# A change to a kernel

A Trainium2 kernel in raw Bass. Each change is traced through the code before it is run; then its result is given, and at the end why.

## The inputs

From the reference program:

~~~python
kernel_name = 'mk_macaron_d1_jaxref_r8_5de910'
_drawn_inputs = setup_inputs
def setup_inputs(seed: int=0):
    np.random.seed(seed)
    _w = jnp.asarray
    def _L0_attn_setup():
        import jax, jax.numpy as jnp
        import numpy as np
        BATCH, SEQ, D_MODEL, STATE_DIM = (8, 256, 128, 128)
        def _cayley_circulant_eigenvalues(a_params, n):
            half_n = n // 2
            a_full = jnp.zeros((n,), dtype=a_params.dtype)
            a_full = a_full.at[1:half_n].set(a_params[:half_n - 1])
            a_full = a_full.at[half_n + 1:].set(-a_params[:half_n - 1][::-1])
            omega = jnp.fft.fft(a_full).imag
            w2 = omega * omega
            denom = 1.0 + w2
            return ((1.0 - w2) / denom + 1j * (-2.0 * omega / denom)).astype(jnp.complex64)
        key = jax.random.key(seed)
        k1, k2, k3, k4 = jax.random.split(key, 4)
        u = jax.random.normal(k1, (BATCH, SEQ, D_MODEL), dtype=jnp.float32)
        a_params = jax.random.normal(k2, (STATE_DIM // 2,), dtype=jnp.float32) * 0.1
        B_w = jax.random.normal(k3, (STATE_DIM, D_MODEL), dtype=jnp.float32) / np.sqrt(D_MODEL).astype(np.float32)
        C_w = jax.random.normal(k4, (D_MODEL, STATE_DIM), dtype=jnp.float32) / np.sqrt(STATE_DIM).astype(np.float32)
        D = jnp.zeros((D_MODEL,), dtype=jnp.float32)
        return {'u': u, 'a_params': a_params, 'B_w': B_w, 'C_w': C_w, 'D': D}
    _L0_attn_in = _L0_attn_setup()
    def _L0_ffn_setup():
        import jax, jax.numpy as jnp
        import numpy as np
        B, S, D = (4, 256, 128)
        E = 8
        F = 512
        T = B * S
        CAP = 160
        key = jax.random.key(seed)
        k1, k2, k3, k4 = jax.random.split(key, 4)
        inputs = jax.random.normal(k1, (B, S, D), dtype=jnp.float32)
        gate_w = jax.random.normal(k2, (D, E), dtype=jnp.float32) / np.sqrt(D)
        w1 = jax.random.normal(k3, (E, D, F), dtype=jnp.float32) / np.sqrt(D)
        w2 = jax.random.normal(k4, (E, F, D), dtype=jnp.float32) / np.sqrt(F)
        return {'inputs': inputs, 'gate_w': gate_w, 'w1': w1, 'w2': w2}
    _L0_ffn_in = _L0_ffn_setup()
    _d = {'L0_attn_u': _L0_attn_in['u'], 'L0_attn_a_params': _L0_attn_in['a_params'], 'L0_attn_B_w': _L0_attn_in['B_w'], 'L0_attn_C_w': _L0_attn_in['C_w'], 'L0_attn_D': _L0_attn_in['D'], 'L0_ffn_gate_w': _L0_ffn_in['gate_w'], 'L0_ffn_w1': _L0_ffn_in['w1'], 'L0_ffn_w2': _L0_ffn_in['w2']}
    _x0 = _d['L0_attn_u']
    _d['L0_attn_u'] = jax.random.normal(jax.random.fold_in(jax.random.key(seed), 1), (8, 512, 128), dtype=_x0.dtype)
    del _x0
    return _d
def setup_inputs(seed=0):
    import zlib
    import numpy as np
    out = dict(_drawn_inputs(seed))
    spreads = {'L0_attn_D': (0.0, 0.8)}
    factors = {}
    for name, (base, spread) in spreads.items():
        noise = np.random.default_rng([zlib.crc32(name.encode()), seed]).standard_normal(out[name].shape)
        drawn = base * np.exp(spread * noise) if base else spread * noise
        out[name] = jnp.asarray(drawn.astype(out[name].dtype))
    for name, factor in factors.items():
        out[name] = (out[name] * factor).astype(out[name].dtype)
    return out
~~~

## The kernel

This version passes the check below. Parts that the changes do not touch are left out, as marked.

~~~python
import concourse.bass as bass
from concourse import mybir
from contextlib import ExitStack
def macaron_moe_ssm_kernel(nc, x_in, x_turned, a_params, b_w, c_w, c_w_turned, d_skip, gate_w, w1, w2,
                           const_center, const_early, const_late, out):
    F32, F16, BF16, I16, I32, U32 = (mybir.dt.float32, mybir.dt.float16, mybir.dt.bfloat16, mybir.dt.int16,
                                     mybir.dt.int32, mybir.dt.uint32)
    ALU, ACT, AX = mybir.AluOpType, mybir.ActivationFunctionType, mybir.AxisListType.X
    NB, SEQ, D = x_in.shape
    E, _, F = w1.shape
    P = 128
    T = NB * SEQ
    TB = SEQ // P
    NG = SEQ // TB
    PITCH = D + E
    NT = T // P
    CAP = 160
    SLOTS = E * CAP
    NS = SLOTS // P
    FC = F // P
    HC = FC // 2
# ... lines 22 to 31 stand in the diff
    ctx = ExitStack()
    with ctx:
        def sb(name, shape, dt=F32):
            return ctx.enter_context(nc.sbuf_tensor(name, shape, dt))
        def sem(name):
            return ctx.enter_context(nc.semaphore(name))
        pair = [ctx.enter_context(nc.psum_tensor(f"pair{i}", [P, 1024], F32)) for i in range(4)]
        bank = [pair[i // 2][:, (i % 2) * 512:(i % 2 + 1) * 512] for i in range(8)]
# ... lines 40 to 42 left out
        at = [0]
        def part(n):
            at[0] += n
# ... lines 46 to 52 stand in the diff
        after_bf = sb("after_bf", [P, P], BF16)
        rev_bf = sb("rev_bf", [P, E], BF16)
        token_half = sb("token_half", [P, NT], F16)
        strip_no = sb("strip_no", [P, NSTRIP, NT], I16)
        place_no = sb("place_no", [P, SW, NT], I16)
        warm_in = sb("warm_in", [P, SEQ], BF16)
        ones_bf = sb("ones_bf", [P, P], BF16)
        restart = [[sb(f"restart{n}_{k}", [P, E, (b1 - b0) * TB], BF16) for k, (b0, b1) in enumerate(PIECES[n])]
# ... lines 61 to 63 left out
        bw = sb("bw", [P, D])
        cw = sb("cw", [P, P])
        cwT = sb("cwT", [P, D + E])
        dsk = sb("dsk", [P, 1])
        gate = sb("gate", [P, E])
        gate_c = sb("gate_c", [P, Q])
        w1s = sb("w1s", [P, E, F])
# ... lines 71 to 77 stand in the diff
        is_top = sb("is_top", [P, NT, E], BF16)
        key = sb("key", [P, NT, E], BF16)
        top_key = sb("top_key", [P, NT])
        chosen = [[sb(f"chosen{n}_{k}", [P, E, (b1 - b0) * TB], BF16) for k, (b0, b1) in enumerate(PIECES[n])]
                  for n in range(2)]
        counted = [[sb(f"counted{n}_{k}", [P, E, (b1 - b0) * TB], BF16) for k, (b0, b1) in enumerate(PIECES[n])]
                   for n in range(2)]
        own_count = sb("own_count", [P, E, NT])
        count = sb("count", [P, NT])
# ... lines 87 to 92 stand in the diff
        hot_tok = sb("hot_tok", [P, NSTRIP, NT], F16)
        unfilled = sb("unfilled", [SW, NSTRIP])
        below = sb("below", [SW, NSTRIP])
        tok_low = sb("tok_low", [SW, NSTRIP])
# ... lines 97 to 102 stand in the diff
        gsd = sb("gsd", [P, NS])
        table_load = sb("table_load", [P, 2])
        grs = sb("grs", [P, NS])
        lg = sb("lg", [P, NS, E])
        lgx = sb("lgx", [P, NS])
        pe_ = sb("prob_e", [P, NS, E])
        psm = sb("prob_sum", [P, NS])
        prc = sb("prob_rc", [P, NS])
        gscale = sb("gscale", [P, NS])
# ... lines 112 to 117 left out
        ct = sb("ct", [P, NG + 1])
        st = sb("st", [P, NG + 1])
# ... lines 120 to 129 left out
        lgs = sb("lgs", [P, NT, E])
# ... lines 131 to 133 left out
        ssd = sb("ssd", [P, 4, TB])
        srs = sb("srs", [P, 2, TB])
# ... lines 136 to 142 stand in the diff
        zc = sb("zc", [P, NG])
# ... lines 144 to 149 stand in the diff
            return rows[b * SEQ:(b + 1) * SEQ, :].rearrange("(p c) d -> p c d", c=TB)
        warm_set, eps_set, place_set, d_center = sem("warm_set"), sem("eps_set"), sem("place_set"), sem("d_center")
        d_early, d_late, d_gate, d_par, d_bw, d_cw, d_cwT, d_dsk = (
            sem(f"d_{n}") for n in ("early", "late", "gate", "par", "bw", "cw", "cwT", "dsk"))
        d_w1 = [sem(f"d_w1_{i}") for i in range(2)]
        d_w2 = [sem(f"d_w2_{i}") for i in range(2)]
        d_xt = [sem(f"d_xt{b}") for b in range(NB)]
        d_x1 = [sem(f"d_x1_{b}") for b in range(NB)]
# ... lines 158 to 163 stand in the diff
        cg_ps, cg_sb, bh_ps, x0_sb, gh_ps, gg_sb = (sem(n) for n in ("cg_ps", "cg_sb", "bh_ps", "x0_sb", "gh_ps",
                                                                      "gg_sb"))
        xj_r, vt_ps, vt_sb, k_ps, k_sb, k0_sb, gate_parts, out_table, turns = (
            sem(n) for n in ("xj_r", "vt_ps", "vt_sb", "k_ps", "k_sb", "k0_sb", "gate_parts", "out_table", "turns"))
        logits = sem("logits")
# ... lines 169 to 190 stand in the diff
        def y_of(b):
            return y_pair(b)[:, :, E:E + 2 * PITCH].rearrange("p h (r c) -> p h r c", c=PITCH)
        def experts_before(j):
            return -(-(j + 1) * P // CAP)
        def tiles_before(e):
            return -(-(e + 1) * CAP // P)
        def steps(text):
            return [(word[0], int(word[1])) for word in text.split()]
        pe_steps = steps("i0 x1 i1 x2 u0 i2 d0 i3 u1 i4 l0 l1 u2 i5 d1 i6 i7 l2 l3 l4 l5 u3 i8 i9 d2 l6 l7 l8 l9 "
# ... lines 200 to 205 left out
        def _(sp):
            sp.dma_start(center[:, :], const_center).then_inc(d_center, 16)
            for b in range(NB):
                sp.dma_start(xt[:, b * SEQ:(b + 1) * SEQ], x_turned[:, b * SEQ:(b + 1) * SEQ]).then_inc(d_xt[b], 16)
            sp.dma_start(bw[:, :], b_w).then_inc(d_bw, 16)
            sp.dma_start(cw[:, :], c_w).then_inc(d_cw, 16)
            sp.dma_start(cwT[:, 0:D], c_w_turned).then_inc(d_cwT, 16)
            sp.dma_start(cl[:, :], const_late).then_inc(d_late, 16)
            for i in range(2):
                h = slice(i * E // 2, (i + 1) * E // 2)
                sp.dma_start(w1s[:, h, :], w1[h].rearrange("e d f -> d e f")).then_inc(d_w1[i], 16)
# ... lines 217 to 229 stand in the diff
        def _(pool):
            links = [0]
            def link(ins):
                links[0] += 1
                ins.then_inc(pool_chain, 1)
                pool.wait_ge(pool_chain, links[0])
# ... lines 236 to 241 left out
            nc.gpsimd.tensor_copy(rev_bf[:, :], rev)
            nc.gpsimd.tensor_copy(before_bf[:, :], before_p)
            nc.gpsimd.tensor_copy(after_bf[:, :], after_p)
            nc.gpsimd.tensor_copy(ident_bf[:, :], ident).then_inc(pool_set, 1)
# ... lines 246 to 288 stand in the diff
            act.dma_start(gate[:, :], gate_w).then_inc(d_gate, 16)
            act.dma_start(ce[:, :], const_early).then_inc(d_early, 16)
# ... lines 291 to 295 left out
            nc.scalar.copy(place_no[:, :, :], iota_place.unsqueeze(2).broadcast_to([P, SW, NT])).then_inc(place_set, 1)
            for k, (b0, b1) in enumerate(TURNED):
                rows = (b1 - b0) * Q
                act.wait_ge(lgT_ps, k + 1)
                nc.scalar.copy(lgT[0:rows, k, :], bank[2 + k][0:rows, :]).then_inc(lgT_sb, 1)
            act.wait_ge(cg_ps, 1)
            nc.scalar.copy(cwT[:, D:D + E], bank[4][:, 0:E]).then_inc(cg_sb, 1)
            act.wait_ge(bh_ps, 1)
            nc.scalar.copy(xj[:, 0, :], bank[6][:, 0:D]).then_inc(x0_sb, 1)
            act.wait_ge(gh_ps, 1)
            nc.scalar.copy(gg[:, :, :], bank[4][:, 0:2 * PITCH].rearrange("p (k c) -> p k c", k=2)).then_inc(gg_sb, 1)
            def copy_w1(e):
                act.wait_ge(w1c_ps, e + 1)
                nc.scalar.copy(w1s[:, e, :], bank[e % 2][:, :]).then_inc(w1c_sb, 1)
# ... lines 310 to 312 left out
            nc.scalar.copy(vt[:, :, :], bank[5][:, :].rearrange("p (j f) -> p j f", j=TB)).then_inc(vt_sb, 1)
            act.wait_ge(k_ps, 1)
            nc.scalar.copy(tab[:, E + PITCH:E + 2 * PITCH], bank[4][:, PITCH:2 * PITCH])
            nc.scalar.copy(tab[:, E + 2 * PITCH:E + 4 * PITCH], bank[6][:, 0:2 * PITCH]).then_inc(k_sb, 1)
            for e in range(E // 2, E):
                copy_w1(e)
            def slots(n):
                def slot_in(j):
                    act.wait_ge(slotT_ps, n * NS + j + 1)
# ... lines 322 to 331 left out
                for kind, i in act_steps:
                    if kind == "i":
                        slot_in(i)
                    elif kind == "g":
                        act.wait_ge(rated, n * NS + NS)
                        nc.scalar.activation(gsd[:, :], gmv[:, :, 1], ACT.Sqrt, bias=eps[:, 0:1]).then_inc(gsd_r, 1)
                        nc.scalar.activation(table_load[:, 1:2], eps[:, 0:1], ACT.Exp)
                    elif kind == "e":
                        act.wait_ge(lg_r, n + 1)
                        nc.scalar.activation(pe_[:, :, :], lg[:, :, :], ACT.Exp).then_inc(pe_r, 1)
# ... lines 342 to 354 stand in the diff
                    act.wait_ge(lag_ps, b - 1)
                nc.scalar.copy(uT[:, b % 2, :], bank[4][:, :]).then_inc(uT_sb, 1)
            def deviation(b):
                act.wait_ge(svar, b + 1)
                if b >= 4:
                    act.wait_ge(y_read, b - 3)
                nc.scalar.activation(ssd[:, b % 4, :], smv[:, b % 2, :, 1], ACT.Sqrt, bias=eps[:, 0:1]).then_inc(ssd_r, 1)
            def normalise(b):
                act.wait_ge(snb_r, b + 1)
                if b >= 2:
                    act.wait_ge(uT_ps, b - 1)
# ... lines 366 to 370 left out
            deviation(1)
            normalise(0)
# ... lines 373 to 379 stand in the diff
                    deviation(i + 2)
                    normalise(i + 2)
            slots(1)
        @block.vector
        def _(dve):
            links = [0]
            def link(ins):
                links[0] += 1
                ins.then_inc(dve_chain, 1)
                dve.wait_ge(dve_chain, links[0])
# ... lines 390 to 446 left out
            def rate(logits_in, t0, wd):
                ts = slice(t0, t0 + wd)
                def by_batch(a):
                    return a.rearrange("p (b c) e -> p b c e", c=TB)
                link(V.reduce_max(top[:, ts].rearrange("p (b c) -> p b c", c=TB), logits_in, axis=AX))
                return V.tensor_tensor(by_batch(is_top[:, ts, :]), logits_in,
                                       by_batch(top[:, ts].unsqueeze(2).broadcast_to([P, wd, E])), ALU.is_equal)
            def choose(n, k, t0, wd):
                first = PIECES[n][k][0] * TB
                ts = slice(t0, t0 + wd)
                link(V.tensor_tensor(key[:, ts, :], is_top[:, ts, :],
                                     rev_bf[:, :].unsqueeze(1).broadcast_to([P, wd, E]), ALU.mult))
                link(V.reduce_max(top_key[:, ts], key[:, ts, :], axis=AX))
                return V.tensor_tensor(chosen[n][k][:, :, t0 - first:t0 - first + wd].rearrange("p e t -> p t e"),
# ... lines 461 to 467 stand in the diff
                        dve.wait_ge(logits, g + 1)
                        nb = g1_ - g0
                        turned = bank[2 + g][:, 0:TB * nb * Q].rearrange("p (c b q) -> p b c q", b=nb, q=Q)
                        ins = rate(turned[:, :, :, 0:E], g0 * TB, nb * TB)
                        if g == 0:
                            link(ins)
                            choose(n, k, g0 * TB, nb * TB)
                    dve.wait_ge(logits, len(TURNED) + 1)
                    link(rate(plain(bank[1], TB), (NB - 1) * TB, TB))
                    t0 = TURNED[-1][0] * TB
# ... lines 478 to 488 stand in the diff
                V.tensor_tensor_scan(counted[n][k][:, :, :].rearrange("p e t -> p (e t)"),
# ... lines 490 to 543 stand in the diff
                    link(V.reciprocal(grs[:, :], gsd[:, :]))
                    dve.wait_ge(slot_logits, n + 1)
                    link(V.tensor_tensor(lg[:, :, :], bank[2][:, 0:NS * E].rearrange("p (t e) -> p t e", e=E),
                                         grs[:, :].unsqueeze(2).broadcast_to([P, NS, E]), ALU.mult))
                    link(V.reduce_max(lgx[:, :], lg[:, :, :], axis=AX))
                    V.tensor_tensor(lg[:, :, :], lg[:, :, :], lgx[:, :].unsqueeze(2).broadcast_to([P, NS, E]),
                                    ALU.subtract).then_inc(lg_r, 1)
# ... lines 551 to 555 left out
                for kind, i in dve_steps:
# ... lines 557 to 560 left out
                    elif kind == "d":
                        dve.wait_ge(eo_ps, n * E + i + 1)
                        V.tensor_copy(eoT[:, i * CAP:(i + 1) * CAP], bank[6 + i % 2][:, 0:CAP]).then_inc(eo_sb, 1)
                    elif kind == "f":
                        half_prob_end()
                    elif kind == "p":
                        if n == 0:
                            powers(ct, st, i, i + 1)
                            if i + 1 == NG.bit_length() - 1:
                                V.memset(z[:, 0:1], 0.0).then_inc(turns, 1)
# ... lines 571 to 585 stand in the diff
            def stats(b):
                dve.wait_ge(d_x1[b], 16)
                for c in range(TB):
                    ins = V.bn_stats(sstat[:, b % 2, c, :], x1[:, b * TB + c, :])
# ... lines 590 to 595 left out
            def shift(b):
                dve.wait_ge(svar, b + 1)
                dve.wait_ge(ssd_r, b + 1)
                if b >= 2:
                    dve.wait_ge(u_r, b - 1)
# ... lines 601 to 629 stand in the diff
                dve.wait_ge(y_ps, b + 1)
                part_of = lgu[:, :, :].rearrange("p (h r) e -> p h r e", h=2)
                sd = ssd[:, b % 4, :].rearrange("p (h r) -> p h r", h=2)
                for r, at_ in enumerate((0, E + 2 * PITCH)):
                    ins = V.tensor_tensor(part_of[:, :, r, :], y_pair(b)[:, :, at_:at_ + E],
                                          sd[:, :, r:r + 1].broadcast_to([P, 2, E]), ALU.mult)
                link(ins)
                V.tensor_tensor(lgs[:, b * TB:(b + 1) * TB, :].rearrange("p (h r) e -> p h r e", h=2),
                                y_of(b)[:, :, :, D:PITCH], part_of, ALU.add).then_inc(y_read, 1)
# ... lines 639 to 642 left out
            for i in range(NB):
                turn_back(i)
                if i + 2 < NB:
# ... lines 646 to 648 left out
                if i >= 1:
                    add_back(i - 1)
# ... lines 651 to 671 stand in the diff
            M = nc.tensor.matmul
            def keep_warm(n, to=4):
                for _ in range(n):
                    M(bank[to][:, :], ones_bf[:, :], warm_in[:, :], start=True, stop=True)
            pe.wait_ge(warm_set, 1)
            keep_warm(6)
            pe.wait_ge(d_center, 16)
            pe.wait_ge(d_gate, 16)
            M(bank[5][:, 0:E], center[:, :], gate[:, :], start=True, stop=True).then_inc(gate_ps, 1)
            keep_warm(2)
            pe.wait_ge(gate_sb, 1)
            def omega():
                pe.wait_ge(d_early, 16)
                pe.wait_ge(d_par, 16)
                M(bank[5][:, E:E + 1], sines[0:P // 2, :], par[:, :], start=True, stop=True).then_inc(omega_ps, 1)
# ... lines 687 to 692 left out
            def turn_logits(k):
                rows = (TURNED[k][1] - TURNED[k][0]) * Q
# ... lines 695 to 700 left out
            def gate_last():
                pe.wait_ge(d_xt[NB - 1], 16)
# ... lines 703 to 706 left out
            def center_w1(e0, e1):
                for e in range(e0, e1):
# ... lines 709 to 712 left out
                    M(bank[e % 2][:, :], center[:, :], w1s[:, e, :], start=True, stop=True).then_inc(w1c_ps, 1)
            def rank(n, k):
                nb = PIECES[n][k][1] - PIECES[n][k][0]
                pe.wait_ge(marked, piece(n, k) + 1)
                if k >= 1:
                    pe.wait_ge(rank_read, piece(n, k - 1) + 1)
                flat = bank[RANKS[n]][:, 0:nb * TB * E]
                q = flat.rearrange("p (e b c) -> p e b c", e=E, c=TB)
                for before in range(k):
                    last = (PIECES[n][before][1] - PIECES[n][before][0]) * TB - 1
                    M(flat.rearrange("p (e t) -> p e t", e=E), ones_bf[:, :],
                      counted[n][before][:, :, last:last + 1].broadcast_to([P, E, nb * TB]),
# ... lines 725 to 757 stand in the diff
                            ins.then_inc(slot_logits, 1)
                    elif kind == "u":
                        pe.wait_ge(slotT_sb, n * NS + tiles_before(i))
                        for half in range(2):
                            if i >= 1:
                                pe.wait_ge(h_sb, n * 2 * E + 2 * (i - 1) + half + 1)
                            for c in range(HC):
                                ch = half * HC + c
                                ins = M(bank[4 + half][:, c * CAP:(c + 1) * CAP],
# ... lines 767 to 779 left out
                    else:
# ... lines 781 to 783 left out
                        if i >= 2:
                            pe.wait_ge(row_sb, n * NS + i - 1)
# ... lines 786 to 794 left out
            M(bank[4][:, 0:E], cw[:, :], gate_c[:, 0:E], start=True, stop=True).then_inc(cg_ps, 1)
            pe.wait_ge(d_late, 16)
            pe.wait_ge(d_bw, 16)
            M(bank[6][:, 0:D], basis_in[:, 0:P], bw[:, :], start=True, stop=True)
            M(bank[6][:, D:2 * D], basis_in[:, P:2 * P], bw[:, :], start=True, stop=True).then_inc(bh_ps, 1)
            pe.wait_ge(cg_sb, 1)
            pe.wait_ge(d_cwT, 16)
            M(bank[4][:, 0:PITCH], basis_out, cwT[:, :], start=True, stop=True)
            M(bank[4][:, PITCH:2 * PITCH], basis_turned, cwT[:, :], start=True, stop=True).then_inc(gh_ps, 1)
# ... lines 804 to 810 stand in the diff
            for k in range(TB):
                ins = nc.tensor.transpose(bank[5][:, k * P:(k + 1) * P], xj[:, k, :], ident)
            ins.then_inc(vt_ps, 1)
            for k in range(TB):
                at_ = k % 2 * PITCH
                ins = M(bank[4 + 2 * (k // 2)][:, at_:at_ + PITCH], xj[:, k, :], gg[:, 0, :], start=True, stop=True)
# ... lines 817 to 822 left out
            def turn_u(b):
                pe.wait_ge(u_r, b + 1)
                if b >= 1:
                    pe.wait_ge(uT_sb, b)
                for c in range(TB):
                    ins = nc.tensor.transpose(bank[4][:, c * P:(c + 1) * P], u[:, b % 2, c, :], ident)
                ins.then_inc(uT_ps, 1)
            def group_sums(b):
                pe.wait_ge(uT_sb, b + 1)
                if b >= 1:
                    pe.wait_ge(va_r, b)
# ... lines 834 to 836 left out
                ins.then_inc(v_ps, 1)
            def within_pairs(b):
                if b >= 2:
                    pe.wait_ge(x2_r, b - 1)
                    pe.wait_ge(y_read, b - 1)
# ... lines 842 to 849 left out
            def within_rest(b):
# ... lines 851 to 856 left out
                M(y[:, 1, E + PITCH:2 * E + 2 * PITCH], ut[3], tab0[:, :], start=False, stop=False,
                  skip_group_check=True).then_inc(lag_ps, 1)
            def read_out(b):
                pe.wait_ge(state_r, b + 1)
# ... lines 861 to 865 left out
                ins.then_inc(y_ps, 1)
            pe.wait_ge(row_sb, NS)
# ... lines 868 to 870 left out
            keep_warm(14, 6)
            turn_u(0)
            for i in range(NB):
                group_sums(i)
                if i >= 1:
                    read_out(i - 1)
                within_pairs(i)
# ... lines 878 to 894 stand in the diff
    eye = np.eye(P)
    k = np.arange(P) % (P // 2)
    rows = np.arange(1, P + 1)
    sines = -2.0 * np.sin(2 * np.pi * ((rows[:, None] * k[None, :]) % P) / P)
    sines[P // 2 - 1:, :] = 0.0
    TB = 4
    t = np.arange(NT)[None, :]
    low = ((t // TB) * P * TB + n[:, None] * TB + t % TB) % (NT * P // 2) + 1.0
    token_code = np.where(np.arange(NT)[None, :] < NT // 2, low, -low)
    early = np.concatenate([
# ... lines 905 to 911 stand in the diff
    alt = (-1.0) ** n
    re_in, im_in = cos, -sin
# ... lines 914 to 916 left out
    late = np.concatenate([re_in, im_in, im_in, -re_in, re_out, im_out, im_out, -re_out], axis=1)
# ... lines 918 to 922 left out
    ins = {n: np.ascontiguousarray(inputs[n]) for n in (
        "L0_attn_u", "L0_attn_a_params", "L0_attn_B_w", "L0_attn_C_w", "L0_attn_D", "L0_ffn_gate_w", "L0_ffn_w1", "L0_ffn_w2")}
# ... lines 925 to 939 left out
~~~

## The check

Each version is built for the chip and then run in the instruction-level simulator with its race detector on. The run must end, and the outputs must be finite and agree with the reference within bounds. A version can fail by a data race, a semaphore race, a deadlock, NaN or inf, wrong values, a read of memory that it has not written, or a refusal by the build. The simulator fills memory that was never written with NaN and refuses most reads of bytes that still belong to an earlier tile.

## Change 1, to the kernel above

~~~diff
--- before.py
+++ after.py
@@ -22,10 +22,11 @@
     Q = 32
     SW = 64
     NSTRIP = SLOTS // SW
-    PIECES = [[(0, NB)], [(0, 3), (3, 6), (6, NB)]]
+    PIECES = [[(0, NB)], [(0, 2), (2, 4), (4, 6), (6, 7), (7, NB)]]
+    RW = D + 2
+    ARRIVE = [(0, 2), (2, 4), (4, 7), (7, NS)]
     TURNED = [(0, 4), (4, NB - 1)]
     HALF = NT // 2
-    ROUTE_FROM = PIECES[1][0][1]
     RANKS = [2, 6]
     SKIP = 2.0 * T
     EPS = 1e-5
@@ -46,7 +47,7 @@
             return ce[:, at[0] - n:at[0]]
         ident, sines = part(P), part(P)
         before_p, after_p = part(P), part(P)
-        rev, iota_place, iota_strip, token_code = part(E), part(SW), part(NSTRIP), part(NT)
+        rev, iota_place, iota_strip, token_code, token_no = part(E), part(SW), part(NSTRIP), part(NT), part(NT)
         basis_in, basis_out, basis_turned = cl[:, 0:2 * P], cl[:, 2 * P:3 * P], cl[:, 3 * P:4 * P]
         ident_bf = sb("ident_bf", [P, P], BF16)
         before_bf = sb("before_bf", [P, P], BF16)
@@ -71,7 +72,7 @@
         w2s = sb("w2s", [P, E, FC, D])
         xt = sb("xt", [P, T])
         x1 = sb("x1", [P, NT, D])
-        x2 = sb("x2", [P, NT, D])
+        x2 = sb("x2", [P, NT, RW])
         xT = sb("xT", [P, 2, SEQ])
         lgT = sb("lgT", [P, 2, SEQ])
         top = sb("top", [P, NT])
@@ -87,6 +88,7 @@
         over = sb("over", [P, NT])
         slot_f = sb("slot_f", [P, NT])
         slot_i = sb("slot_i", [P, NT], I16)
+        slot_u = sb("slot_u", [P, NT], U32)
         split_i = sb("split_i", [P, 2, NT], I16)
         hot_place = sb("hot_place", [P, SW, NT], F16)
         hot_strip = sb("hot_strip", [P, NSTRIP, NT], F16)
@@ -97,6 +99,8 @@
         tok_high = sb("tok_high", [SW, NSTRIP])
         tok = sb("tok", [P, NS], U32)
         xg = sb("xg", [P, NS, D])
+        xs = sb("xs", [P, NS, RW])
+        tok_s = sb("tok_s", [P, NS], U32)
         xcT = sb("xcT", [P, SLOTS])
         gstat = sb("gstat", [P, NS, 6])
         gmv = sb("gmv", [P, NS, 2])
@@ -136,7 +140,6 @@
         snb = sb("snb", [P, 2, TB])
         u = sb("u", [P, 2, TB, D])
         uT = sb("uT", [P, 2, SEQ])
-        vq = sb("vq", [P, NG])
         va = sb("va", [P, NG])
         vb = sb("vb", [P, NG])
         z = sb("z", [P, NG + 1])
@@ -144,6 +147,7 @@
         zs = sb("zs", [P, NG])
         state = sb("state", [P, 2, NG])
         x1_dram = nc.dram_tensor("x1_scratch", [T, D], F32, kind="Internal").ap()
+        slots_dram = nc.dram_tensor("slots_scratch", [SLOTS, RW], F32, kind="Internal").ap()
         x_rows = x_in.rearrange("b s d -> (b s) d")
         out_rows = out.rearrange("b s d -> (b s) d")
         def tiles(rows, b):
@@ -158,6 +162,8 @@
         d_fill = sem("d_fill")
         d_gather = [sem(f"d_gather{j}") for j in range(NS)]
         d_scatter = sem("d_scatter")
+        d_empty, d_push = sem("d_empty"), sem("d_push")
+        d_slots = [sem(f"d_slots{g}") for g in range(len(ARRIVE))]
         d_out = sem("d_out")
         pool_set, pool_chain, dve_chain = sem("pool_set"), sem("pool_chain"), sem("dve_chain")
         gate_ps, gate_sb, omega_ps = sem("gate_ps"), sem("gate_sb"), sem("omega_ps")
@@ -169,22 +175,20 @@
         lgT_ps, lgT_sb = sem("lgT_ps"), sem("lgT_sb")
         def piece(n, k):
             return n * len(PIECES[0]) + k
-        def hot_parts(n, k):
-            t0, t1 = (b * TB for b in PIECES[n][k])
-            return [(t0, (t0 + t1) // 2), ((t0 + t1) // 2, t1)] if n == 0 else [(t0, t1)]
-        def parts_before(n, k):
-            return sum(len(hot_parts(m, j)) for m in range(2) for j in range(len(PIECES[m])) if (m, j) < (n, k))
+        HOT_PARTS = [(0, HALF), (HALF, NT)]
+        def arrival(j):
+            return next(g for g, (j0, j1) in enumerate(ARRIVE) if j0 <= j < j1)
         marked, ranked, rank_read, hot, placed, indexed = (sem(n) for n in ("marked", "ranked", "rank_read", "hot",
                                                                             "placed", "indexed"))
+        empty_set, token_set, slotted, tok_r = (sem(n) for n in ("empty_set", "token_set", "slotted", "tok_r"))
         w1c_ps, w1c_sb = sem("w1c_ps"), sem("w1c_sb")
         rated, slotT_ps, slotT_sb, slot_logits = (sem(n) for n in ("rated", "slotT_ps", "slotT_sb", "slot_logits"))
         gsd_r, lg_r, pe_r = (sem(n) for n in ("gsd_r", "lg_r", "pe_r"))
         h_ps, h_sb, eo_ps, eo_sb, row_ps, row_sb = (sem(n) for n in ("h_ps", "h_sb", "eo_ps", "eo_sb", "row_ps",
                                                                      "row_sb"))
         svar, ssd_r, snb_r, u_r = (sem(n) for n in ("svar", "ssd_r", "snb_r", "u_r"))
-        uT_ps, uT_sb, v_ps, vq_sb, va_r, vb_r, z_r = (sem(n) for n in ("uT_ps", "uT_sb", "v_ps", "vq_sb", "va_r",
-                                                                       "vb_r", "z_r"))
-        zc_r, zs_r, state_r, lag_ps, y_ps, y_read, x2_r = (sem(n) for n in ("zc_r", "zs_r", "state_r", "lag_ps",
+        uT_ps, uT_sb, v_ps, va_r, z_r = (sem(n) for n in ("uT_ps", "uT_sb", "v_ps", "va_r", "z_r"))
+        zs_r, state_r, lag_ps, y_ps, y_read, x2_r = (sem(n) for n in ("zs_r", "state_r", "lag_ps",
                                                                             "y_ps", "y_read", "x2_r"))
         def y_pair(b):
             return pair[b % 2][:, :].rearrange("p (h c) -> p h c", h=2)
@@ -217,13 +221,19 @@
                 for e in range(i * E // 2, (i + 1) * E // 2):
                     sp.dma_start(w2s[:, e, :, :], w2[e].rearrange("(c p) d -> p c d", p=P)).then_inc(d_w2[i], 16)
             sp.dma_start(x1_dram, x_rows).then_inc(d_fill, 16)
+            sp.wait_ge(empty_set, 1)
+            sp.dma_start(slots_dram.rearrange("(j p) c -> p j c", p=P), xs[:, :, :]).then_inc(d_empty, 16)
             sp.wait_ge(d_fill, 16)
             sp.wait_ge(d_scatter, 16 * NS)
             for b in range(NB):
                 sp.dma_start(x1[:, b * TB:(b + 1) * TB, :], tiles(x1_dram, b)).then_inc(d_x1[b], 16)
             for b in range(NB):
                 sp.wait_ge(x2_r, b + 1)
-                sp.dma_start(tiles(out_rows, b), x2[:, b * TB:(b + 1) * TB, :]).then_inc(d_out, 16)
+                sp.dma_start(tiles(out_rows, b), x2[:, b * TB:(b + 1) * TB, 0:D]).then_inc(d_out, 16)
+            sp.wait_ge(d_push, 16 * NT)
+            for g, (j0, j1) in enumerate(ARRIVE):
+                sp.dma_start(xs[:, j0:j1, :], slots_dram[j0 * P:j1 * P, :].rearrange("(j p) c -> p j c", p=P))\
+                    .then_inc(d_slots[g], 16)
             sp.wait_ge(d_out, 16 * NB)
             sp.wait_ge(d_scatter, 16 * NS * 2)
         @block.gpsimd
@@ -246,43 +256,45 @@
             nc.gpsimd.tensor_copy(strip_no[:, :, :], iota_strip.unsqueeze(2).broadcast_to([P, NSTRIP, NT]))
             nc.gpsimd.tensor_copy(token_half[:, :], token_code).then_inc(pool_set, 1)
             nc.gpsimd.memset(xg[:, :, :], 0.0).then_inc(pool_set, 1)
+            link(nc.gpsimd.memset(xs[:, :, :], 0.0))
+            nc.gpsimd.memset(xs[:, :, D:D + 1], SKIP).then_inc(empty_set, 1)
+            nc.gpsimd.tensor_copy(x2[:, :, D:D + 1], token_no.unsqueeze(2)).then_inc(token_set, 1)
             pool.wait_ge(gate_sb, 1)
             nc.gpsimd.tensor_copy(eye_gate[:, 0:D], ident)
             nc.gpsimd.tensor_copy(eye_gate[:, D:PITCH], gate_c[:, 0:E])
             nc.gpsimd.tensor_copy(tab[:, 0:E], gate_c[:, 0:E])
             nc.gpsimd.tensor_copy(tab0[:, PITCH:PITCH + E], gate_c[:, 0:E]).then_inc(gate_parts, 1)
-            def gather(n):
-                pool.wait_ge(indexed, n + 1)
+            def gather():
+                pool.wait_ge(indexed, 1)
                 pool.wait_ge(pool_set, 3)
-                if n == 1:
-                    pool.wait_ge(d_out, 16 * NB)
-                    pool.wait_ge(row_sb, NS)
                 for j in range(NS):
-                    pool.indirect_dma_start(xg[:, j, :], None, (x_rows, out_rows)[n],
+                    pool.indirect_dma_start(xg[:, j, :], None, x_rows,
                                             bass.IndirectOffsetOnAxis(ap=tok[:, j:j + 1], axis=0),
                                             bounds_check=T - 1, oob_is_err=False).then_inc(d_gather[j], 16)
             def scatter(n):
-                if n == 0:
-                    pool.wait_ge(d_fill, 16)
+                pool.wait_ge(*((d_fill, 16), (d_out, 16 * NB))[n])
+                if n == 1:
+                    pool.wait_ge(tok_r, 1)
                 for j in range(NS):
                     pool.wait_ge(row_sb, n * NS + j + 1)
                     pool.indirect_dma_start((x1_dram, out_rows)[n],
-                                            bass.IndirectOffsetOnAxis(ap=tok[:, j:j + 1], axis=0),
+                                            bass.IndirectOffsetOnAxis(ap=(tok, tok_s)[n][:, j:j + 1], axis=0),
                                             xnew[:, j, :], None,
                                             bounds_check=T - 1, oob_is_err=False).then_inc(d_scatter, 16)
-            gather(0)
+            def push(k):
+                b0, b1 = PIECES[1][k]
+                pool.wait_ge(slotted, k + 1)
+                pool.wait_ge(x2_r, b1)
+                for t in range(b0 * TB, b1 * TB):
+                    pool.indirect_dma_start(slots_dram, bass.IndirectOffsetOnAxis(ap=slot_u[:, t:t + 1], axis=0),
+                                            x2[:, t, :], None,
+                                            bounds_check=SLOTS - 1, oob_is_err=False).then_inc(d_push, 16)
+            gather()
             scatter(0)
-            pool.wait_ge(turns, 1)
-            for b in range(NB):
-                pool.wait_ge(vq_sb, b + 1)
-                if b >= 1:
-                    pool.wait_ge(z_r, b)
-                nc.gpsimd.tensor_tensor(vb[:, :], vq[:, :], st[:, 0:NG], ALU.mult).then_inc(vb_r, 1)
-                pool.wait_ge(z_r, b + 1)
-                if b >= 1:
-                    pool.wait_ge(state_r, b)
-                nc.gpsimd.tensor_tensor(zc[:, :], z[:, 0:NG], ct[:, 0:NG], ALU.mult).then_inc(zc_r, 1)
-            gather(1)
+            pool.wait_ge(token_set, 1)
+            pool.wait_ge(d_empty, 16)
+            for k in range(len(PIECES[1])):
+                push(k)
             scatter(1)
         @block.scalar
         def _(act):
@@ -342,13 +354,6 @@
                     else:
                         relu(i)
             slots(0)
-            def turned_part(b):
-                act.wait_ge(v_ps, b + 1)
-                if b >= 1:
-                    act.wait_ge(vb_r, b)
-                v = bank[5][:, 0:NG]
-                nc.scalar.copy(vq[0:P // 2, :], v[P // 2:P, :])
-                nc.scalar.copy(vq[P // 2:P, :], v[0:P // 2, :]).then_inc(vq_sb, 1)
             def copy_uT(b):
                 act.wait_ge(uT_ps, b + 1)
                 if b >= 2:
@@ -373,7 +378,6 @@
             copy_uT(0)
             normalise(1)
             for i in range(NB):
-                turned_part(i)
                 if i + 1 < NB:
                     copy_uT(i + 1)
                 if i + 2 < NB:
@@ -461,7 +465,7 @@
                                        key[:, ts, :], top_key[:, ts].unsqueeze(2).broadcast_to([P, wd, E]), ALU.is_equal)
             def plain(a, wd):
                 return a[:, 0:wd * E].rearrange("p (b c e) -> p b c e", c=TB, e=E)
-            def mark(n, k, parts=(True, True)):
+            def mark(n, k):
                 b0, b1 = PIECES[n][k]
                 if n == 0:
                     for g, (g0, g1_) in enumerate(TURNED):
@@ -478,11 +482,8 @@
                     link(choose(n, k, t0, NT - t0))
                 else:
                     wd = (b1 - b0) * TB
-                    if parts[0]:
-                        dve.wait_ge(y_read, b1)
-                        link(rate(lgs[:, b0 * TB:b1 * TB, :].rearrange("p (b c) e -> p b c e", c=TB), b0 * TB, wd))
-                    if not parts[1]:
-                        return
+                    dve.wait_ge(y_read, b1)
+                    link(rate(lgs[:, b0 * TB:b1 * TB, :].rearrange("p (b c) e -> p b c e", c=TB), b0 * TB, wd))
                     link(choose(n, k, b0 * TB, wd))
                 count_up(n, k)
             def count_up(n, k):
@@ -490,54 +491,51 @@
                                      restart[n][k][:, :, :].rearrange("p e t -> p (e t)"),
                                      chosen[n][k][:, :, :].rearrange("p e t -> p (e t)"), 0.0,
                                      ALU.mult, ALU.add).then_inc(marked, 1)
-            def make_hot(n, k, parts=(True, True)):
+            def number(n, k, into):
                 b0, b1 = PIECES[n][k]
                 wd = (b1 - b0) * TB
                 ts = slice(b0 * TB, b1 * TB)
-                if parts[0]:
-                    dve.wait_ge(ranked, piece(n, k) + 1)
-                    if n == 0:
-                        dve.wait_ge(pool_set, 2)
-                        dve.wait_ge(place_set, 1)
-                    rank = bank[RANKS[n]][:, 0:wd * E].rearrange("p (e t) -> p e t", e=E)
-                    V.tensor_tensor(own_count[:, :, ts], rank, chosen[n][k][:, :, :], ALU.mult).then_inc(rank_read, 1)
-                    dve.wait_ge(rank_read, piece(n, k) + 1)
-                    link(V.reduce_sum(count[:, ts], own_count[:, :, ts].rearrange("p e t -> p t e"), axis=AX))
-                    V.tensor_scalar(over[:, ts], count[:, ts], CAP + 0.5, SKIP, ALU.is_gt, ALU.mult)
-                    link(V.scalar_tensor_tensor(slot_f[:, ts], top_key[:, ts], -float(CAP), count[:, ts],
-                                                ALU.mult, ALU.add))
-                    link(V.scalar_tensor_tensor(slot_i[:, ts], slot_f[:, ts], float(SLOTS - 1), over[:, ts],
-                                                ALU.add, ALU.add))
-                    V.tensor_scalar(split_i[:, 0, ts], slot_i[:, ts], SW - 1, None, ALU.bitwise_and)
-                    link(V.tensor_scalar(split_i[:, 1, ts], slot_i[:, ts], SW.bit_length() - 1, None,
-                                         ALU.logical_shift_right))
-                if not parts[1]:
-                    return
-                link(V.tensor_tensor(hot_strip[:, :, ts], split_i[:, 1, ts].unsqueeze(1).broadcast_to([P, NSTRIP, wd]),
-                                     strip_no[:, :, ts], ALU.is_equal))
-                V.tensor_tensor(hot_tok[:, :, ts], hot_strip[:, :, ts],
-                                token_half[:, ts].unsqueeze(1).broadcast_to([P, NSTRIP, wd]), ALU.mult)
-                for t0, t1 in hot_parts(n, k):
+                dve.wait_ge(ranked, piece(n, k) + 1)
+                rank = bank[RANKS[n]][:, 0:wd * E].rearrange("p (e t) -> p e t", e=E)
+                V.tensor_tensor(own_count[:, :, ts], rank, chosen[n][k][:, :, :], ALU.mult).then_inc(rank_read, 1)
+                dve.wait_ge(rank_read, piece(n, k) + 1)
+                link(V.reduce_sum(count[:, ts], own_count[:, :, ts].rearrange("p e t -> p t e"), axis=AX))
+                V.tensor_scalar(over[:, ts], count[:, ts], CAP + 0.5, SKIP, ALU.is_gt, ALU.mult)
+                link(V.scalar_tensor_tensor(slot_f[:, ts], top_key[:, ts], -float(CAP), count[:, ts],
+                                            ALU.mult, ALU.add))
+                return V.scalar_tensor_tensor(into[:, ts], slot_f[:, ts], float(SLOTS - 1), over[:, ts],
+                                              ALU.add, ALU.add)
+            def make_hot():
+                link(number(0, 0, slot_i))
+                dve.wait_ge(pool_set, 2)
+                dve.wait_ge(place_set, 1)
+                V.tensor_scalar(split_i[:, 0, :], slot_i[:, :], SW - 1, None, ALU.bitwise_and)
+                link(V.tensor_scalar(split_i[:, 1, :], slot_i[:, :], SW.bit_length() - 1, None,
+                                     ALU.logical_shift_right))
+                link(V.tensor_tensor(hot_strip[:, :, :], split_i[:, 1, :].unsqueeze(1).broadcast_to([P, NSTRIP, NT]),
+                                     strip_no[:, :, :], ALU.is_equal))
+                V.tensor_tensor(hot_tok[:, :, :], hot_strip[:, :, :],
+                                token_half[:, :].unsqueeze(1).broadcast_to([P, NSTRIP, NT]), ALU.mult)
+                for t0, t1 in HOT_PARTS:
                     V.tensor_tensor(hot_place[:, :, t0:t1],
                                     split_i[:, 0, t0:t1].unsqueeze(1).broadcast_to([P, SW, t1 - t0]),
                                     place_no[:, :, t0:t1], ALU.is_equal).then_inc(hot, 1)
-            def index(n):
+            def index():
                 code = bank[7][0:SW, 0:NSTRIP]
-                dve.wait_ge(placed, n + 1)
+                dve.wait_ge(placed, 1)
                 V.tensor_scalar(unfilled[:, :], code, 0.0, SKIP / (HALF * P), ALU.is_equal, ALU.mult)
                 link(V.tensor_scalar(below[:, :], code, -1.0, -1.0, ALU.mult, ALU.add))
                 V.scalar_tensor_tensor(tok_low[:, :], code, -1.0, below[:, :], ALU.add, ALU.max)
                 link(V.scalar_tensor_tensor(tok_high[:, :], code, 0.0, unfilled[:, :], ALU.is_lt, ALU.add))
-                if n == 1:
-                    dve.wait_ge(d_scatter, 16 * NS)
                 for r in range(P // SW):
                     ins = V.scalar_tensor_tensor(tok[r * SW:(r + 1) * SW, :], tok_high[:, r::P // SW], float(HALF * P),
                                                  tok_low[:, r::P // SW], ALU.mult, ALU.add)
                 ins.then_inc(indexed, 1)
             def slots(n):
+                rows = (xg, xs)[n]
                 def slot_in(j):
-                    dve.wait_ge(d_gather[j], 16 * (n + 1))
-                    link(V.bn_stats(gstat[:, j, :], xg[:, j, :]))
+                    dve.wait_ge(*((d_gather[j], 16), (d_slots[arrival(j)], 16))[n])
+                    link(V.bn_stats(gstat[:, j, :], rows[:, j, 0:D]))
                     V.bn_aggr(gmv[:, j, :], gstat[:, j, :]).then_inc(rated, 1)
                 def half_prob():
                     dve.wait_ge(gsd_r, n + 1)
@@ -571,15 +569,17 @@
                     else:
                         dve.wait_ge(row_ps, n * NS + i + 1)
                         V.scalar_tensor_tensor(xnew[:, i, :], bank[2 + i % 2][:, 0:P],
-                                               gscale[:, i:i + 1], xg[:, i, :], ALU.mult, ALU.add).then_inc(row_sb, 1)
+                                               gscale[:, i:i + 1], rows[:, i, 0:D], ALU.mult, ALU.add).then_inc(row_sb, 1)
+                    if kind == "f" and n == 1:
+                        V.tensor_copy(tok_s[:, :], xs[:, :, D:D + 1].rearrange("p j o -> p (j o)")).then_inc(tok_r, 1)
             V.memset(c1[:, 0:1], 1.0)
             V.memset(s1[:, 0:1], 0.0)
             eigenvalues()
             dve.wait_ge(pool_set, 1)
             mark(0, 0)
-            make_hot(0, 0)
+            make_hot()
             lagged_inputs()
-            index(0)
+            index()
             outward_tables()
             powers(ct, st, 0, 5)
             slots(0)
@@ -601,29 +601,28 @@
                 link(V.reciprocal(srs[:, b % 2, :], ssd[:, b % 4, :]))
                 V.scalar_tensor_tensor(snb[:, b % 2, :], smv[:, b % 2, :, 0], -1.0, srs[:, b % 2, :],
                                        ALU.mult, ALU.mult).then_inc(snb_r, 1)
+            halves = [(slice(P // 2, P), slice(0, P // 2)), (slice(0, P // 2), slice(P // 2, P))]
             def turn_back(b):
-                dve.wait_ge(vq_sb, b + 1)
-                V.tensor_tensor(va[:, :], bank[5][:, 0:NG], ct[:, 0:NG], ALU.mult).then_inc(va_r, 1)
+                dve.wait_ge(v_ps, b + 1)
+                V.tensor_tensor(va[:, :], bank[5][:, 0:NG], ct[:, 0:NG], ALU.mult)
+                for src, dst in halves:
+                    ins = V.tensor_tensor(vb[dst, :], bank[5][src, 0:NG], st[src, 0:NG], ALU.mult)
+                ins.then_inc(va_r, 1)
             def carry(b):
                 dve.wait_ge(va_r, b + 1)
-                dve.wait_ge(vb_r, b + 1)
-                if b >= 1:
-                    dve.wait_ge(zc_r, b)
-                V.tensor_tensor_scan(z[:, 1:NG + 1], va[:, :], vb[:, :], 0.0, ALU.add, ALU.add).then_inc(z_r, 1)
+                V.tensor_tensor_scan(z[:, 1:NG + 1], va[:, :], vb[:, :], 0.0, ALU.add, ALU.subtract).then_inc(z_r, 1)
                 dve.wait_ge(z_r, b + 1)
-                for h in range(2):
-                    src, dst = slice((1 - h) * P // 2, (2 - h) * P // 2), slice(h * P // 2, (h + 1) * P // 2)
-                    ins = V.tensor_tensor(zs[dst, :], z[src, 0:NG], st[src, 0:NG], ALU.mult)
-                ins.then_inc(zs_r, 1)
+                for src, dst in halves:
+                    V.tensor_tensor(zs[dst, :], z[src, 0:NG], st[src, 0:NG], ALU.mult)
+                V.tensor_tensor(zc[:, :], z[:, 0:NG], ct[:, 0:NG], ALU.mult).then_inc(zs_r, 1)
             def turn_forth(b):
                 dve.wait_ge(zs_r, b + 1)
-                dve.wait_ge(zc_r, b + 1)
                 if b >= 2:
                     dve.wait_ge(y_ps, b - 1)
                 V.tensor_tensor(state[:, b % 2, :], zc[:, :], zs[:, :], ALU.add).then_inc(state_r, 1)
             def add_back(b):
                 dve.wait_ge(y_ps, b + 1)
-                V.tensor_tensor(x2[:, b * TB:(b + 1) * TB, :].rearrange("p (h r) d -> p h r d", h=2), y_of(b)[:, :, :, 0:D],
+                V.tensor_tensor(x2[:, b * TB:(b + 1) * TB, 0:D].rearrange("p (h r) d -> p h r d", h=2), y_of(b)[:, :, :, 0:D],
                                 x1[:, b * TB:(b + 1) * TB, :].rearrange("p (h r) d -> p h r d", h=2),
                                 ALU.add).then_inc(x2_r, 1)
             def gate_back(b):
@@ -651,21 +650,16 @@
                     gate_back(i - 1)
                 if i + 2 < NB:
                     shift(i + 2)
-                if i == ROUTE_FROM:
-                    mark(1, 0, (True, False))
-                if i == ROUTE_FROM + 1:
-                    mark(1, 0, (False, True))
-                if i == ROUTE_FROM + 2:
-                    make_hot(1, 0, (True, False))
-                if i == ROUTE_FROM + 3:
-                    make_hot(1, 0, (False, True))
-            mark(1, 1)
+                if i in (2, 4, 6):
+                    mark(1, i // 2 - 1)
+                if i in (3, 5, 7):
+                    number(1, i // 2 - 1, slot_u).then_inc(slotted, 1)
+            mark(1, 3)
             gate_back(NB - 1)
-            mark(1, 2)
+            number(1, 3, slot_u).then_inc(slotted, 1)
+            mark(1, 4)
             add_back(NB - 1)
-            make_hot(1, 1)
-            make_hot(1, 2)
-            index(1)
+            number(1, 4, slot_u).then_inc(slotted, 1)
             slots(1)
         @block.tensor
         def _(pe):
@@ -725,33 +719,34 @@
                       start=(before == 0), stop=False)
                 ends = counted[n][k][:, :, :].rearrange("p e (b c) -> p e b c", c=TB)[:, :, :, TB - 1:TB]
                 M(q, before_bf[:, :], ends.broadcast_to([P, E, nb, TB]), start=(k == 0), stop=False)
-                M(q[:, :, 1:nb, :], after_bf[:, :], ends[:, :, 0:nb - 1, :].broadcast_to([P, E, nb - 1, TB]),
-                  start=False, stop=False)
+                if nb > 1:
+                    M(q[:, :, 1:nb, :], after_bf[:, :], ends[:, :, 0:nb - 1, :].broadcast_to([P, E, nb - 1, TB]),
+                      start=False, stop=False)
                 M(flat, ident_bf[:, :], counted[n][k][:, :, :].rearrange("p e t -> p (e t)"),
                   start=False, stop=True).then_inc(ranked, 1)
-            def place(n, k):
-                for part_no, (t0, t1) in enumerate(hot_parts(n, k)):
-                    pe.wait_ge(hot, parts_before(n, k) + part_no + 1)
+            def place():
+                for part_no, (t0, t1) in enumerate(HOT_PARTS):
+                    pe.wait_ge(hot, part_no + 1)
                     for t in range(t0, t1):
                         ins = M(bank[7][0:SW, 0:NSTRIP], hot_place[:, :, t], hot_tok[:, :, t],
                                 start=(t == 0), stop=(t == NT - 1))
-                if k == len(PIECES[n]) - 1:
-                    ins.then_inc(placed, 1)
+                ins.then_inc(placed, 1)
             def slots(n):
                 for kind, i in pe_steps:
                     if kind == "x":
                         keep_warm(i)
                     elif kind == "i":
-                        pe.wait_ge(d_gather[i], 16 * (n + 1))
+                        pe.wait_ge(*((d_gather[i], 16), (d_slots[arrival(i)], 16))[n])
                         if i >= 2:
                             pe.wait_ge(slotT_sb, n * NS + i - 1)
                         elif n == 0:
                             pe.wait_ge(w1c_sb, E)
-                        nc.tensor.transpose(bank[i % 2][:, 0:P], xg[:, i, :], ident)\
+                        nc.tensor.transpose(bank[i % 2][:, 0:P], (xg, xs)[n][:, i, 0:D], ident)\
                             .then_inc(slotT_ps, 1)
                     elif kind == "l":
                         pe.wait_ge(slotT_sb, n * NS + i + 1)
-                        pe.wait_ge(indexed, n + 1)
+                        if n == 0:
+                            pe.wait_ge(indexed, 1)
                         ins = M(bank[2][:, i * E:(i + 1) * E], xcT[:, i * P:(i + 1) * P], gate_c[:, 0:E],
                                 start=True, stop=True)
                         if i == NS - 1:
@@ -804,7 +799,7 @@
             pe.wait_ge(pool_set, 1)
             rank(0, 0)
             center_w1(0, E // 2)
-            place(0, 0)
+            place()
             pe.wait_ge(xj_r, 1)
             pe.wait_ge(x0_sb, 1)
             pe.wait_ge(gg_sb, 1)
@@ -878,17 +873,16 @@
                 if i + 1 < NB:
                     turn_u(i + 1)
                 within_rest(i)
-                if i == ROUTE_FROM + 2:
-                    rank(1, 0)
-                if i == ROUTE_FROM + 4:
-                    place(1, 0)
-            rank(1, 1)
+                if i in (3, 5, 7):
+                    rank(1, i // 2 - 1)
             read_out(NB - 1)
-            place(1, 1)
-            rank(1, 2)
-            keep_warm(8, 0)
-            place(1, 2)
-            keep_warm(16, 0)
+            rank(1, 3)
+            rank(1, 4)
+            keep_warm(12, 0)
+            pe.wait_ge(slotted, len(PIECES[1]))
+            keep_warm(12, 0)
+            pe.wait_ge(d_push, 16 * NT)
+            keep_warm(4, 0)
             slots(1)
 def shape_constants(np, P, E, SW, NSTRIP, NT):
     n = np.arange(P)
@@ -905,7 +899,7 @@
         eye, sines,
         (n[:, None] < n[None, :]).astype(float), (n[:, None] > n[None, :]).astype(float),
         np.tile(E - np.arange(E), (P, 1)), np.tile(np.arange(SW), (P, 1)), np.tile(np.arange(NSTRIP), (P, 1)),
-        token_code], axis=1)
+        token_code, (t // TB) * P * TB + n[:, None] * TB + t % TB], axis=1)
     q = np.arange(P // 2)
     cos = np.cos(2 * np.pi * ((n[:, None] * q[None, :]) % P) / P)
     sin = np.sin(2 * np.pi * ((n[:, None] * q[None, :]) % P) / P)
~~~

### Trace

1. Hunks in order.
- Constants: `PIECES[1]` has five pieces; `RW`=130; `ARRIVE`; new constant `token_no`.
- Buffers: `x2` widens to `RW`; new `slot_u`, `xs`, `tok_s`, `slots_dram` [1280,130]; `vq` goes.
- Semaphores: new `d_empty`, `d_push`, `d_slots`, `empty_set`, `token_set`, `slotted`, `tok_r`; `vq_sb`, `vb_r`, `zc_r` go.
- sp: stores `xs` to `slots_dram`, reloads it after `d_push`.
- pool: memsets `xs`, writes the token column of `x2`, `gather` runs once, new `push`; the `vb`/`zc` loop goes.
- act: `turned_part` goes.
- dve: `number`, `make_hot`, `index`, `slots` read `rows`, `tok_s` copy; `turn_back` and `carry` take over `vb`, `zc`; new schedule.
- pe: `rank` guards `nb > 1`; `place` once; `slots` sources; new schedule.
- Host: `token_no` column.

2. Sizes. NB=8, TB=4, T=4096, NT=32, NG=128, SLOTS=1280, NS=10, SKIP=8192. SBUF grows by 5200 (`xs`) + 256 + 128 + 40 − 512 = 5112 bytes per partition. Some allocations are left out, so the total cannot be formed.

3. Who else reads the slot rows in round 1? The pe transpose, `bn_stats` and the final `scalar_tensor_tensor` move to `xs`. On act, `slot_in` prints only `act.wait_ge(slotT_ps, ...)`, and no hunk touches lines 322 to 331. The output name `xcT` suggests centring; whether those lines read `xg` is left out.

4. Filling `xs`. Pool runs `link(memset(xs))`, then the column-128 memset increments `empty_set`; sp waits on it before the store, and pool waits `d_empty` ≥ 16 before the pushes. Is the reload into `xs` ordered after the store that reads it? sp waits `d_push` ≥ 512, and the pushes follow the `d_empty` wait, so the chain holds. All 32 pushes count 16 each, and the waits on sp and pe are for the full 512.

5. Column 129 of `x2`. `push` sends `x2[:, t, :]`, all 130 columns. Writers: `add_back` writes `0:D`, columns 0 to 127; pool writes `x2[:, :, D:D + 1]`, column 128. `xs` gets a full memset, `x2` gets none in the printed lines. The old `x2` was fully written by `add_back`, and the unchanged lines 236 to 241 predate the wider shape; they are left out. So the first push, t=0, reads column 129 of `x2`, which no printed line writes. The simulator holds NaN there. The bytes travel to `slots_dram` and to `xs[:, :, 129]`; the printed compute readers of `xs` take `0:D` and `D:D + 1` only, so the NaN reaches no output, but the DMA itself reads unwritten memory on every schedule.

6. Token column. `token_no` = b·512 + p·4 + c matches `tiles`, `(p c)` with c=4. Pool waits `token_set` ≥ 1 before pushing; `x2_r` ≥ b1 (2, 4, 6, 7, 8) covers `add_back`. The pool write precedes `add_back(0)` through `scatter(0)`, `d_scatter`, `d_x1`, and the columns differ anyway.

7. Slots. `slot_f` = −160·`top_key` + `count`, with `top_key` = 8 − e, so slot = 160e + count − 1, range 0 to 1279; overflow adds 8192 and exceeds `bounds_check=SLOTS - 1`. Empty slots keep token 8192 > 4095 and are skipped by `scatter(1)`. A float result written to U32 by `scalar_tensor_tensor` already occurs for `tok`, and the values lie below 2^24.

8. Routing schedule. `piece(1,k)` = 1 + k. `mark(1,0)` at i=2 waits `y_read` ≥ 2; `gate_back(0)` and `gate_back(1)` were issued at i=1, 2. Likewise i=4 needs 4, i=6 needs 6; `mark(1,3)` needs 7, given at i=7; `mark(1,4)` follows `gate_back(7)`. Pe `rank(1,0)` at i=3 waits `marked` ≥ 2, from dve i=2. Dve `number(1,0)` at i=3 waits `ranked` ≥ 2; pe i=3 needs `state_r` ≥ 3 and `x2_r`, `y_read` ≥ 2, all from dve i=2 or earlier if `turn_forth(i)` sits in trip i (lines 646 to 648, left out). At the tail: `read_out(7)`, `rank(1,3)` waits `marked` ≥ 5 and `rank_read` ≥ 4, both issued before `gate_back(7)`; `rank(1,4)` waits `marked` ≥ 6, `rank_read` ≥ 5. No cycle shows.

9. Does `over` race in `number`? It is written without an increment, then the `slot_f` instruction is linked. The Trainium skill, page "PSUM — Partial Sum Buffer", calls the VectorE queue strict FIFO, and the link wait precedes the read. `top_key`, `count`, `slot_u` slices differ per piece; `slotted` orders each push.

10. `turn_back`. `v_ps` ≥ b+1 replaces `vq_sb`. Each instruction has one PSUM input and one SBUF input with the same `src`. `va_r` rides on the last of three, guarding bank 5 for `group_sums`. Sign: old vb[dst] = v[src]·st[dst]; new v[src]·st[src]. The scan switches to subtract, right if st[p+64] = −st[p]; the eigenvalue lines are left out. Overwrite of `va`, `vb` at b+1 follows `z_r` ≥ b+1, waited in `carry`.

11. Removed waits. `turns` ≥ 1 went with the pool loop; `ct`, `st`, `z[:, 0:1]` are now read only on dve, after many later dve waits. The scan of b+1 rewrites `z` after `zs_r` ≥ b+1 in `turn_forth`. `zc`, `zs` of b+1 overwrite what `turn_forth(b)` read; `turn_back(b+1)`, issued later, increments `va_r`, which `carry` waits on. `tok` is no longer rewritten, so dropping the `d_scatter` wait in `index` costs nothing.

12. Banks in round 1. `indexed` ≥ 2 used to guard banks 0 to 3. Now pe waits `slotted` ≥ 5, issued after `add_back(7)` and `gate_back(7)`, before the later writes. The first `keep_warm(12, 0)` writes bank 0 after `rank(1,4)`, whose `marked` ≥ 6 follows the batch-6 readers of `pair[0]`. Bank 6 is free after `slotted` ≥ 5.

13. `tok_s` copy. It reads column 128 of all ten tiles at step "f", which follows `rated` for all tiles via `gsd_r`, and each `slot_in` waited its `d_slots` group. `scatter(1)` waits `tok_r` and `d_out` ≥ 128. `xnew` rewrite in round 1 follows `d_scatter` ≥ 160 through sp and `d_x1`.

14. Weighing. Waits, counts and banks close in the printed lines. The open fault is step 5: every push reads `x2[:, t, 129]`, never written, on every schedule. If the simulator flags that read or checks DMA data for finiteness, the run stops at the first push; if it carries the NaN silently, the version can pass. The forecast is a failure on the read of unwritten memory.

Verdict before the run: it reads memory that it has not written, or goes out of bounds (chance of passing: 35 in 100).

### Result

The version read memory that it had not written, or went out of bounds.

~~~text
RuntimeError: Attempt to read data for sbuf tensor x2 (id: 36) accessed memory that's partially uninitialized
~~~

## Trying a fix

Step 5 found this fault: the partially uninitialized `x2` of the message is column 129, which `push` sends with `x2[:, t, :]`. A repair can write `x2[:, :, D + 1:RW]` before `token_set`; doing so on pool keeps the 130-column rows.

~~~diff
--- before.py
+++ after.py
@@ -259,4 +259,5 @@
             link(nc.gpsimd.memset(xs[:, :, :], 0.0))
             nc.gpsimd.memset(xs[:, :, D:D + 1], SKIP).then_inc(empty_set, 1)
+            nc.gpsimd.memset(x2[:, :, D + 1:RW], 0.0)
             nc.gpsimd.tensor_copy(x2[:, :, D:D + 1], token_no.unsqueeze(2)).then_inc(token_set, 1)
             pool.wait_ge(gate_sb, 1)
~~~

Column 129 is zeroed ahead of the increment of `token_set`, column 128 holds the token, and `x2_r` covers columns 0 to 127, so each push reads written bytes. The memset touches no column that another instruction writes and adds no count or space. The remaining risk is a fault that stopping at the push hid: the reload of `xs`, the round 1 schedule, or the sign of `st` in left-out lines. A pass is the likelier outcome. Chance of passing: 76 in 100.

The patched version passed the check.

The run confirms that writing column 129 ahead of the pushes ends the refused read, and that no second fault shows in the simulator; it was not run on a chip. The patch writes the column before the pushes read it and adds no wait. By the printed code no output depends on that column, so the patch satisfies the check and changes no result; its price is one more pool instruction. `RW = D + 1` would be another place to mend, untested here.

## Why change 1 failed

The deciding rule comes from the message: a DMA's read of an SBUF tensor is refused when any byte of its source was never written, whether or not the value is used later. Before the change `x2` was D columns wide, `add_back` wrote all of them, and the only DMA that read them was the store to `out_rows`, so no read could meet an unwritten byte.

By the printed code only the checker objects: the column travels to `slots_dram` and `xs`, and the printed compute readers of `xs` take `0:D` or `D:D + 1`. A chip was not run.

The trace in hindsight. Step 5 decided it, with the right cause. Step 2 undercounts: `const_early` gains the 32 columns of `token_no`, and `ce`, into which it is loaded whole, likely grows by 128 bytes per partition that the sum of 5112 omits; this had no part in the failure. The message settles the doubt of step 14: the simulator refuses the read and does not carry the NaN along. Together with the repair, which writes column 129 alone, it also shows that the left-out lines do not fill that column. Steps 3, 8 and 10 rested on left-out lines (act's `slot_in`, the place of `turn_forth`, the sign symmetry of `st`), and step 2 formed no total. The patched version differs by the one memset only, so those doubts close for the simulator.

To carry over. When a buffer is widened with extra or padding columns and a DMA moves whole rows of it, list the writer of every column of the new width before that DMA, including columns that nothing later uses.
